# Shorter start-up and drain for the graph-attention kernel: split weight semaphores, earlier Q/K projections, tail work spread over Activation, Vector and Pool

A Trainium2 kernel in raw Bass, reviewed for correctness before it was run.

## The reference

~~~python
import numpy as np
import jax
import jax.numpy as jnp
def _softmax(x, axis=-1):
    return jax.nn.softmax(x, axis=axis)
def _gelu(x):
    return jax.nn.gelu(x, approximate=True)
def _silu(x):
    return jax.nn.silu(x)
def _sigmoid(x):
    return jax.nn.sigmoid(x)
def _layernorm(x, axis=-1, eps=1e-05):
    m = jnp.mean(x, axis=axis, keepdims=True)
    v = jnp.var(x, axis=axis, keepdims=True)
    return (x - m) / jnp.sqrt(v + eps)
def _scatter_add(tgt, idx, src, axis=0):
    return tgt.at[idx].add(src)
def _segment_sum(src, seg, n):
    return jax.ops.segment_sum(src, seg, n)
kernel_name = 'mk_adj_resnorm_d1_adj_r2_34e60a'
def setup_inputs(seed: int=0):
    np.random.seed(seed)
    _w = jnp.asarray
    def _rec_inputs():
        import jax
        import jax.numpy as jnp
        _gk = jax.random.key(seed)
        x = -0.0002928 + 1 * jax.random.normal(jax.random.fold_in(_gk, 1), (16, 512, 256), jnp.float32)
        _a = jax.random.bernoulli(jax.random.fold_in(_gk, 2), 0.00390625, (16, 512, 512))
        _a = jnp.logical_or(_a, jnp.swapaxes(_a, -1, -2))
        _a = jnp.logical_or(_a, jnp.eye(512, dtype=bool))
        adj = _a.astype(jnp.int32)
        return (x, adj)
    x, adj = _rec_inputs()
    def _L0_gnn_setup():
        import jax, jax.numpy as jnp
        import numpy as np
        B, N, D = (8, 512, 256)
        NH = 8
        DK = D // NH
        key = jax.random.key(seed)
        ks = jax.random.split(key, 6)
        x = jax.random.normal(ks[0], (B, N, D), dtype=jnp.float32)
        adj = jax.random.randint(ks[1], (B, N, N), 0, 2, dtype=jnp.int32)
        adj = jnp.maximum(adj, jnp.eye(N, dtype=jnp.int32)[None])
        s = 1.0 / np.sqrt(D)
        Wq = jax.random.normal(ks[2], (D, D), dtype=jnp.float32) * s
        Wk = jax.random.normal(ks[3], (D, D), dtype=jnp.float32) * s
        Wv = jax.random.normal(ks[4], (D, D), dtype=jnp.float32) * s
        Wo = jax.random.normal(ks[5], (D, D), dtype=jnp.float32) * s
        return {'x': x, 'adj': adj, 'Wq': Wq, 'Wk': Wk, 'Wv': Wv, 'Wo': Wo}
    _L0_gnn_all = _L0_gnn_setup()
    _L0_gnn_in = {k: v for k, v in _L0_gnn_all.items() if k in ('Wq', 'Wk', 'Wv', 'Wo')}
    del _L0_gnn_all
    return {'x': x, 'adj': adj, 'L0_gnn_Wq': _L0_gnn_in['Wq'], 'L0_gnn_Wk': _L0_gnn_in['Wk'], 'L0_gnn_Wv': _L0_gnn_in['Wv'], 'L0_gnn_Wo': _L0_gnn_in['Wo']}
def reference(x, adj, L0_gnn_Wq, L0_gnn_Wk, L0_gnn_Wv, L0_gnn_Wo):
    import jax
    import jax.numpy as jnp
    def _L0_gnn_ref(x, adj, Wq, Wk, Wv, Wo):
        import jax, jax.numpy as jnp
        import numpy as np
        B, N, D = (8, 512, 256)
        NH = 8
        DK = D // NH
        b, n, d = x.shape
        sqrt_dk = jnp.asarray(np.sqrt(DK), dtype=x.dtype)
        def heads(t):
            return t.reshape(b, n, NH, DK).transpose(0, 2, 1, 3)
        q = heads(x @ Wq)
        k = heads(x @ Wk)
        v = heads(x @ Wv)
        scores = jnp.einsum('bhnd,bhmd->bhnm', q, k) / sqrt_dk
        mask = adj.astype(bool)[:, None]
        scores = jnp.where(mask, scores, -jnp.inf)
        attn = jax.nn.softmax(scores, axis=-1)
        out = jnp.einsum('bhnm,bhmd->bhnd', attn, v)
        out = out.transpose(0, 2, 1, 3).reshape(b, n, d)
        return jax.nn.relu(out) @ Wo
    x = _layernorm(x + _L0_gnn_ref(x, adj, L0_gnn_Wq, L0_gnn_Wk, L0_gnn_Wv, L0_gnn_Wo), axis=-1)
    return x
_drawn_inputs = setup_inputs
def setup_inputs(seed=0):
    import zlib
    import numpy as np
    out = dict(_drawn_inputs(seed))
    spreads = {}
    factors = {}
    for name, (base, spread) in spreads.items():
        noise = np.random.default_rng([zlib.crc32(name.encode()), seed]).standard_normal(out[name].shape)
        drawn = base * np.exp(spread * noise) if base else spread * noise
        out[name] = jnp.asarray(drawn.astype(out[name].dtype))
    for name, factor in factors.items():
        out[name] = (out[name] * factor).astype(out[name].dtype)
    return out
~~~

## The kernel before

This version passed the check below.

~~~python
from contextlib import ExitStack
import numpy as np
import concourse.bass as bass
from concourse import mybir
F32 = mybir.dt.float32
F32R = mybir.dt.float32r
BF16 = mybir.dt.bfloat16
I32 = mybir.dt.int32
ALU = mybir.AluOpType
ACT = mybir.ActivationFunctionType
P = 128
NEG_EDGE = 1.0e30
EPS = 1e-5
def build(nc, x, adj, wq, wk, wv, wo, out):
    B, N, D = x.shape
    NH, DK = 8, D // 8
    NT = N // P
    DT = D // P
    HG = P // DK
    NG = NH // HG
    GS = NT * HG
    STEPS = NG * GS
    AHEAD = 3
    SCALE = -1.0 / float(np.sqrt(DK))
    assert (NT, DT, HG, NG) == (4, 2, 4, 2)
    x_d = x.rearrange("b (t p) d -> b p t d", p=P)
    adj_d = adj.rearrange("b (t p) m -> b p t m", p=P)
    out_d = out.rearrange("b (t p) d -> b p t d", p=P)
    with ExitStack() as ctx:
        def sb(name, shape, dt=F32):
            return ctx.enter_context(nc.sbuf_tensor(name, shape, dt))
        def sem(name):
            return ctx.enter_context(nc.semaphore(name))
        def psum(name, shape):
            return ctx.enter_context(nc.psum_tensor(name, shape, F32))
        ident = sb("ident", [P, P])
        w_in = sb("w_in", [P, 4, DT, D])
        w_hi = sb("w_hi", [P, 4, DT, D], F32R)
        w_lo = sb("w_lo", [P, 4, DT, D], F32R)
        x_in = sb("x_in", [P, NT, D])
        x_res = sb("x_res", [P, NT, D])
        adj_in = sb("adj_in", [P, NT, N], I32)
        mask = sb("mask", [P, NT, N], BF16)
        xt_hi = sb("xt_hi", [P, DT, N], F32R)
        xt_lo = sb("xt_lo", [P, DT, N], F32R)
        qk_parts = sb("qk_parts", [P, 4, N], F32R)
        HIGH, LOW = (1, 2), (0, 3)
        stacks = sb("stacks", [3 * DK, 2, NH, N], F32R)
        v_sb = sb("v_sb", [P, NT, D])
        masked_sc = sb("masked_sc", [P, 4, N])
        row_min = sb("row_min", [P, STEPS])
        probs = sb("probs", [P, 4, N])
        den = sb("den", [P, NG, GS])
        rden = sb("rden", [P, NG, GS])
        rden_x = sb("rden_x", [P, NG, GS, DK])
        rden_t = sb("rden_t", [P, N])
        probs_t = [sb(f"probs_t{g}", [P, HG, NT, N]) for g in range(NG)]
        relu_t = sb("relu_t", [P, NG, N])
        relu_hi = sb("relu_hi", [P, NG, N], F32R)
        relu_lo = sb("relu_lo", [P, NG, N], F32R)
        z = sb("z", [P, NT, D])
        stats = sb("stats", [P, NT, 6])
        mean_var = sb("mean_var", [P, NT, 2])
        var_eps = sb("var_eps", [P, NT])
        rstd = sb("rstd", [P, NT])
        minus_half = sb("minus_half", [P, NT])
        out_sb = sb("out_sb", [P, NT, D])
        sc_ps = psum("sc_ps", [P, 2, N])
        tr_ps = psum("tr_ps", [P, 2, N])
        av_ps = psum("av_ps", [P, NG, N])
        work_ps = psum("work_ps", [P, 2, N])
        s_const = sem("s_const")
        s_w = sem("s_w")
        s_whi = sem("s_whi")
        s_wlo = sem("s_wlo")
        s_x = sem("s_x")
        s_xres = sem("s_xres")
        s_adj = sem("s_adj")
        s_mask = sem("s_mask")
        s_stack = [sem(f"s_stack{h}") for h in range(HG)]
        s_scored = sem("s_scored")
        s_masked = sem("s_masked")
        s_exped = sem("s_exped")
        s_turned = sem("s_turned")
        s_copied_a = sem("s_copied_a")
        s_copied_v = sem("s_copied_v")
        s_av = sem("s_av")
        s_recip = sem("s_recip")
        s_rdx = sem("s_rdx")
        s_rd = sem("s_rd")
        s_rdc = sem("s_rdc")
        s_relu = sem("s_relu")
        s_rhi = sem("s_rhi")
        s_rlo = sem("s_rlo")
        s_xt = sem("s_xt")
        s_xhi = sem("s_xhi")
        s_xlo = sem("s_xlo")
        s_qk = sem("s_qk")
        s_qkhi = sem("s_qkhi")
        s_qklo = sem("s_qklo")
        s_v = sem("s_v")
        s_vc = sem("s_vc")
        s_y = sem("s_y")
        s_z = sem("s_z")
        s_stats = sem("s_stats")
        s_aggr = sem("s_aggr")
        s_ve = sem("s_ve")
        s_rstd = sem("s_rstd")
        s_norm = sem("s_norm")
        s_out = sem("s_out")
        STACKED = 3 * 16
        block = ctx.enter_context(nc.Block())
        def over_batches(eng, batch):
            batch(0, True, False)
            batch(1, False, False)
            with eng.Fori(2, B - 1) as b:
                batch(b, False, False)
            batch(B - 1, False, True)
        def start_met(instruction):
            return instruction.wait_op(s_const, 1, "sem-ge")
        @block.sync
        def _(sp):
            def load_x(b):
                sp.dma_start(x_in[:], x_d[b]).then_inc(s_x, 16)
            def load_adj(b):
                sp.dma_start(adj_in[:], adj_d[b]).then_inc(s_adj, 16)
            def stack(g):
                pairs = (slice(1, 3), slice(1, 4, 2), slice(0, 3, 2))
                for h in range(HG):
                    for r, parts in enumerate(pairs):
                        sp.dma_start(stacks[r * DK:(r + 1) * DK, :, HG * g + h, :].bitcast(F32),
                                     qk_parts[h * DK:(h + 1) * DK, parts, :].bitcast(F32)
                                     ).then_inc(s_stack[h], 16)
            def stack_g0(b):
                sp.wait_ge(s_qklo, 4 * b + 2)
                stack(0)
            load_x(0)
            for i, w in enumerate((wq, wk, wv, wo)):
                sp.dma_start(w_in[:, i], w.rearrange("(c p) n -> p c n", p=P)).then_inc(s_w, 16)
            load_adj(0)
            stack_g0(0)
            def batch(b, first, last):
                if not last:
                    sp.wait_ge(s_xt, 2 * b + 2)
                    load_x(b + 1)
                    sp.wait_ge(s_mask, NT * b + NT)
                    load_adj(b + 1)
                sp.wait_ge(s_qklo, 4 * b + 4)
                stack(1)
                if not first:
                    sp.wait_ge(s_z, 2 * (b - 1))
                    sp.dma_start(x_res[:], x_d[b - 1]).then_inc(s_xres, 16)
                if not last:
                    stack_g0(b + 1)
                if not first:
                    sp.wait_ge(s_norm, NT * b)
                    sp.dma_start(out_d[b - 1], out_sb[:]).then_inc(s_out, 16)
            over_batches(sp, batch)
            sp.wait_ge(s_z, 2 * (B - 1))
            sp.dma_start(x_res[:], x_d[B - 1]).then_inc(s_xres, 16)
            sp.wait_ge(s_norm, NT * B)
            sp.dma_start(out_d[B - 1], out_sb[:]).then_inc(s_out, 16)
            sp.wait_ge(s_out, 16 * B)
        @block.tensor
        def _(pe):
            def scores(b, s):
                g, t, h = s // GS, s % GS // HG, s % HG
                if t == 0:
                    pe.wait_ge(s_stack[h], STACKED * (2 * b + g + 1))
                if not (isinstance(b, int) and b == 0 and s < 2):
                    pe.wait_ge(s_masked, STEPS * b + s - 1)
                pe.matmul(sc_ps[:, s % 2, :], stacks[:, 0, HG * g + h, t * P:(t + 1) * P],
                          stacks[:, 1, HG * g + h, :], start=True, stop=True).then_inc(s_scored, 1)
            def turn(b, s):
                if not (isinstance(b, int) and b == 0 and s < 2):
                    pe.wait_ge(s_copied_a if s % 2 == 0 else s_copied_v, STEPS // 2 * b + s // 2)
                pe.wait_ge(s_exped, STEPS * b + s + 1)
                for m in range(NT):
                    last = pe.transpose(tr_ps[:, s % 2, m * P:(m + 1) * P],
                                        probs[:, s % 4, m * P:(m + 1) * P], ident[:])
                last.then_inc(s_turned, 1)
            def turn_x(b, c):
                if c == 0:
                    pe.wait_ge(s_x, 16 * (b + 1))
                for t in range(NT):
                    last = pe.transpose(work_ps[:, 1 - c, t * P:(t + 1) * P],
                                        x_in[:, t, c * P:(c + 1) * P], ident[:])
                last.then_inc(s_xt, 1)
            def project_qk(which, g, bank, c):
                for n, (wp, xp) in enumerate(((w_hi, xt_hi), (w_hi, xt_lo), (w_lo, xt_hi))):
                    last = pe.matmul(work_ps[:, bank, :], wp[:, which, c, g * P:(g + 1) * P], xp[:, c, :],
                                     start=(c == 0 and n == 0), stop=(c == DT - 1 and n == 2))
                if c == DT - 1:
                    last.then_inc(s_qk, 1)
            def project_v(half, bank, i):
                t = 2 * half + i
                n = 0
                for c in range(DT):
                    for xp, wp in ((xt_hi, w_hi), (xt_lo, w_hi), (xt_hi, w_lo)):
                        last = pe.matmul(work_ps[:, bank, i * D:(i + 1) * D], xp[:, c, t * P:(t + 1) * P],
                                         wp[:, 2, c, :], start=(n == 0), stop=(n == 3 * DT - 1))
                        n += 1
                if i == 1:
                    last.then_inc(s_v, 1)
            def turn_rden(g, bank):
                for t in range(NT):
                    r = rden_x[:, g, t * HG:(t + 1) * HG, :].rearrange("p h d -> p (h d)")
                    last = pe.transpose(work_ps[:, bank, t * P:(t + 1) * P], r, ident[:])
                last.then_inc(s_rd, 1)
            def attend(g, m):
                for h in range(HG):
                    c0 = (HG * g + h) * DK
                    last = pe.matmul(av_ps[h * DK:(h + 1) * DK, g, :], v_sb[:, m, c0:c0 + DK],
                                     probs_t[g][:, h, m, :], start=(m == 0), stop=(m == NT - 1))
                if m == NT - 1:
                    last.then_inc(s_av, 1)
            def project_out(t):
                i, n = t % 2, 0
                for g in range(NG):
                    for rp, wp in ((relu_hi, w_hi), (relu_hi, w_lo), (relu_lo, w_hi)):
                        last = pe.matmul(av_ps[:, t // 2, i * D:(i + 1) * D], rp[:, g, t * P:(t + 1) * P],
                                         wp[:, 3, g, :], start=(n == 0), stop=(n == 3 * NG - 1))
                        n += 1
                if i == 1:
                    last.then_inc(s_y, 1)
            def all_copied(b):
                pe.wait_ge(s_copied_a, STEPS // 2 * b)
                pe.wait_ge(s_copied_v, STEPS // 2 * b)
            pe.wait_ge(s_const, 2)
            turn_x(0, 0)
            turn_x(0, 1)
            pe.wait_ge(s_wlo, 4)
            pe.wait_ge(s_xhi, 2)
            pe.wait_ge(s_xlo, 2)
            for c in range(DT):
                project_qk(0, 0, 1, c)
            for c in range(DT):
                project_qk(1, 0, 0, c)
            for s in range(AHEAD):
                scores(0, s)
            def batch(b, first, last):
                for s in range(STEPS):
                    ahead = s + AHEAD
                    if ahead < STEPS:
                        scores(b, ahead)
                    elif not last:
                        scores(b + 1, ahead - STEPS)
                    turn(b, s)
                    if s == 0:
                        if first:
                            pe.wait_ge(s_qklo, 2)
                        else:
                            pe.wait_ge(s_rdc, 2 * b - 1)
                        project_qk(0, 1, 0, 0)
                    if s == 1:
                        project_qk(0, 1, 0, 1)
                    if s == 2:
                        project_qk(1, 1, 1, 0)
                    if s == 3:
                        project_qk(1, 1, 1, 1)
                    if s in (4, 5, 6, 8) and not first:
                        if s == 4:
                            all_copied(b)
                            pe.wait_ge(s_z, 2 * b - 2)
                        attend(1, (4, 5, 6, 8).index(s))
                    if s == 7 and not first:
                        pe.wait_ge(s_rdx, 2 * b)
                        pe.wait_ge(s_qklo, 4 * b + 3)
                        turn_rden(1, 0)
                    if s == 9:
                        pe.wait_ge(s_qklo, 4 * b + 4)
                        project_v(0, 1, 0)
                    if s == 10:
                        project_v(0, 1, 1)
                    if s == 11:
                        if first:
                            pe.wait_ge(s_qklo, 3)
                        else:
                            pe.wait_ge(s_rdc, 2 * b)
                        project_v(1, 0, 0)
                    if s == 12:
                        project_v(1, 0, 1)
                    if s == 13 and not last:
                        pe.wait_ge(s_vc, 2 * b + 1)
                        turn_x(b + 1, 0)
                    if s == 14 and not last:
                        pe.wait_ge(s_vc, 2 * b + 2)
                        turn_x(b + 1, 1)
                    if s == 15 and not first:
                        pe.wait_ge(s_rlo, 2 * b)
                        project_out(0)
                    if s == 16 and not first:
                        project_out(1)
                    if s == 17 and not last:
                        pe.wait_ge(s_xhi, 2 * b + 4)
                        pe.wait_ge(s_xlo, 2 * b + 4)
                        project_qk(0, 0, 1, 0)
                    if s == 18 and not last:
                        project_qk(0, 0, 1, 1)
                    if s == 19 and not last:
                        project_qk(1, 0, 0, 0)
                    if s == 20 and not last:
                        project_qk(1, 0, 0, 1)
                    if s in (22, 24, 26, 28):
                        if s == 22:
                            pe.wait_ge(s_copied_a, STEPS // 2 * b + GS // 2)
                            pe.wait_ge(s_copied_v, STEPS // 2 * b + GS // 2)
                            pe.wait_ge(s_vc, 2 * b + 2)
                            if not first:
                                pe.wait_ge(s_z, 2 * b - 1)
                        attend(0, (s - 22) // 2)
                    if s == 21:
                        pe.wait_ge(s_rdx, 2 * b + 1)
                        if not last:
                            pe.wait_ge(s_qklo, 4 * b + 5)
                        turn_rden(0, 1)
                    if s == 23 and not first:
                        project_out(2)
                    if s == 25 and not first:
                        project_out(3)
            over_batches(pe, batch)
            all_copied(B)
            pe.wait_ge(s_z, 2 * (B - 1))
            for m in range(NT):
                attend(1, m)
            pe.wait_ge(s_rdx, 2 * B)
            turn_rden(1, 0)
            pe.wait_ge(s_rlo, 2 * B)
            for t in range(NT):
                project_out(t)
        @block.scalar
        def _(act):
            def exp(b, s, first):
                g = s // GS
                if not first and s % GS == 0:
                    act.wait_ge(s_recip, 2 * b - 1 + g)
                if not (first and s < 4):
                    act.wait_ge(s_turned, STEPS * b + s - 3)
                act.wait_ge(s_masked, STEPS * b + s + 1)
                act.activation(probs[:, s % 4, :], masked_sc[:, s % 4, :], ACT.Exp,
                               bias=row_min[:, s:s + 1], scale=-1.0,
                               accum_out=den[:, g, s % GS:s % GS + 1]).then_inc(s_exped, 1)
            def copy_turned(b, s, first):
                g, t, h = s // GS, s % GS // HG, s % HG
                if s % GS == 0 and not first:
                    act.wait_ge(s_av, 2 * b - 1 + g)
                act.wait_ge(s_turned, STEPS * b + s + 1)
                act.copy(probs_t[g][:, h, :, t * P:(t + 1) * P],
                         tr_ps[:, s % 2, :].rearrange("p (m n) -> p m n", m=NT)).then_inc(s_copied_a, 1)
            def high_x(b, c):
                act.wait_ge(s_xt, 2 * b + c + 1)
                act.copy(xt_hi[:, c, :], work_ps[:, 1 - c, :]).then_inc(s_xhi, 1)
            def high_qk(b, which, g, bank):
                act.wait_ge(s_qk, 4 * b + 2 * g + which + 1)
                act.copy(qk_parts[:, HIGH[which], :], work_ps[:, bank, :]).then_inc(s_qkhi, 1)
            def copy_v(b, half, bank, first):
                if not first:
                    act.wait_ge(s_av, 2 * b)
                act.wait_ge(s_v, 2 * b + half + 1)
                act.copy(v_sb[:, 2 * half:2 * half + 2, :].rearrange("p t d -> p (t d)"),
                         work_ps[:, bank, :]).then_inc(s_vc, 1)
            def copy_rden(n, bank):
                act.wait_ge(s_relu, n)
                act.wait_ge(s_rd, n + 1)
                act.copy(rden_t[:], work_ps[:, bank, :]).then_inc(s_rdc, 1)
            high_x(0, 0)
            high_x(0, 1)
            high_qk(0, 0, 0, 1)
            high_qk(0, 1, 0, 0)
            def batch(b, first, last):
                for s in range(STEPS):
                    exp(b, s, first)
                    if s == 0 and not first:
                        copy_turned(b - 1, STEPS - 2, False)
                    if s % 2 == 0 and s >= 2:
                        copy_turned(b, s - 2, first)
                    if s == 3:
                        high_qk(b, 0, 1, 0)
                    if s == 5:
                        high_qk(b, 1, 1, 1)
                    if s == 10 and not first:
                        copy_rden(2 * b - 1, 0)
                    if s == 12:
                        copy_v(b, 0, 1, first)
                    if s == 14:
                        copy_v(b, 1, 0, first)
                    if s == 15 and not last:
                        high_x(b + 1, 0)
                    if s == 16 and not last:
                        high_x(b + 1, 1)
                    if s == 20 and not last:
                        high_qk(b + 1, 0, 0, 1)
                    if s == 22 and not last:
                        high_qk(b + 1, 1, 0, 0)
                    if s == 24:
                        copy_rden(2 * b, 1)
            over_batches(act, batch)
            copy_turned(B - 1, STEPS - 2, False)
            copy_rden(2 * B - 1, 0)
        @block.vector
        def _(dve):
            def mask_and_min(b, s, first):
                g, t = s // GS, s % GS // HG
                if g == 0 and s % HG == 0:
                    dve.wait_ge(s_mask, NT * b + t + 1)
                if not (first and s < 4):
                    dve.wait_ge(s_exped, STEPS * b + s - 3)
                dve.wait_ge(s_scored, STEPS * b + s + 1)
                start_met(dve.tensor_tensor_reduce(
                    masked_sc[:, s % 4, :], sc_ps[:, s % 2, :], mask[:, t, :], 1.0, 3.0e38,
                    ALU.add, ALU.min, row_min[:, s:s + 1])).then_inc(s_masked, 1)
            def copy_turned(b, s, first):
                g, t, h = s // GS, s % GS // HG, s % HG
                if s % GS == 1 and not first:
                    dve.wait_ge(s_av, 2 * b - 1 + g)
                dve.wait_ge(s_turned, STEPS * b + s + 1)
                dve.tensor_copy(probs_t[g][:, h, :, t * P:(t + 1) * P],
                                tr_ps[:, s % 2, :].rearrange("p (m n) -> p m n", m=NT)).then_inc(s_copied_v, 1)
            def low_x(b, c):
                dve.wait_ge(s_xhi, 2 * b + c + 1)
                dve.tensor_tensor(xt_lo[:, c, :], work_ps[:, 1 - c, :],
                                  xt_hi[:, c, :].bitcast(F32), ALU.subtract).then_inc(s_xlo, 1)
            def low_qk(b, which, g, bank):
                dve.wait_ge(s_qkhi, 4 * b + 2 * g + which + 1)
                dve.tensor_tensor(qk_parts[:, LOW[which], :], work_ps[:, bank, :],
                                  qk_parts[:, HIGH[which], :].bitcast(F32), ALU.subtract).then_inc(s_qklo, 1)
            def invert(b, g, first):
                if not first:
                    dve.wait_ge(s_rdx, 2 * b - 1 + g)
                dve.wait_ge(s_exped, STEPS * b + GS * (g + 1))
                dve.reciprocal(rden[:, g, :], den[:, g, :]).then_inc(s_recip, 1)
            def relu(b, g, first):
                dve.wait_ge(s_rdc, 2 * b + g + 1)
                dve.wait_ge(s_av, 2 * b + g + 1)
                if not first:
                    dve.wait_ge(s_rlo, 2 * b - 1 + g)
                dve.scalar_tensor_tensor(out=relu_t[:, g, :], in0=av_ps[:, g, :], scalar=0.0, in1=rden_t[:],
                                         op0=ALU.max, op1=ALU.mult).then_inc(s_relu, 1)
            def add_residual(b, half):
                two = slice(2 * half, 2 * half + 2)
                if half == 0:
                    dve.wait_ge(s_xres, 16 * (b + 1))
                    dve.wait_ge(s_norm, NT * b)
                dve.wait_ge(s_y, 2 * b + half + 1)
                dve.tensor_tensor(z[:, two, :], av_ps[:, half, :].rearrange("p (t d) -> p t d", t=2),
                                  x_res[:, two, :], ALU.add).then_inc(s_z, 1)
            def node_stats(b, t):
                dve.wait_ge(s_z, 2 * b + t // 2 + 1)
                dve.bn_stats(stats[:, t, :], z[:, t, :]).then_inc(s_stats, 1)
            def node_mean_var(b):
                for t in range(NT):
                    dve.wait_ge(s_stats, NT * b + t + 1)
                    start_met(dve.bn_aggr(mean_var[:, t, :], stats[:, t, :])).then_inc(s_aggr, 1)
            dve.wait_ge(s_w, 4 * 16)
            for i, c in enumerate((SCALE, 1.0, 1.0, 1.0)):
                dve.tensor_scalar(w_hi[:, i], w_in[:, i], c, None, ALU.mult).then_inc(s_whi, 1)
            for i, c in enumerate((SCALE, 1.0, 1.0, 1.0)):
                dve.wait_ge(s_whi, i + 1)
                dve.scalar_tensor_tensor(out=w_lo[:, i], in0=w_in[:, i], scalar=c,
                                         in1=w_hi[:, i].bitcast(F32), op0=ALU.mult,
                                         op1=ALU.subtract).then_inc(s_wlo, 1)
            low_x(0, 0)
            low_x(0, 1)
            low_qk(0, 0, 0, 1)
            low_qk(0, 1, 0, 0)
            def batch(b, first, last):
                for s in range(STEPS):
                    mask_and_min(b, s, first)
                    if s in (0, 2) and not first:
                        copy_turned(b - 1, STEPS - 3 + s, False)
                    if s % 2 == 0 and s >= 4:
                        copy_turned(b, s - 3, first)
                    if s == 1 and not first:
                        invert(b - 1, 1, False)
                    if s == 4:
                        low_qk(b, 0, 1, 0)
                    if s == 6:
                        low_qk(b, 1, 1, 1)
                    if s == 12 and not first:
                        relu(b - 1, 1, False)
                    if s == 17:
                        invert(b, 0, first)
                        if not last:
                            low_x(b + 1, 0)
                    if s == 18 and not last:
                        low_x(b + 1, 1)
                    if s == 20 and not first:
                        add_residual(b - 1, 0)
                    if s == 21 and not last:
                        low_qk(b + 1, 0, 0, 1)
                    if s == 23 and not last:
                        low_qk(b + 1, 1, 0, 0)
                    if s in (25, 26) and not first:
                        node_stats(b - 1, s - 25)
                    if s == 28 and not first:
                        add_residual(b - 1, 1)
                    if s in (29, 30) and not first:
                        node_stats(b - 1, s - 27)
                    if s == 31:
                        if not first:
                            node_mean_var(b - 1)
                        relu(b, 0, first)
            over_batches(dve, batch)
            for s in (STEPS - 3, STEPS - 1):
                copy_turned(B - 1, s, False)
            invert(B - 1, 1, False)
            relu(B - 1, 1, False)
            for half in range(2):
                add_residual(B - 1, half)
            for t in range(NT):
                node_stats(B - 1, t)
            node_mean_var(B - 1)
        @block.gpsimd
        def _(pool):
            pool.memset(ident[:], 0.0).then_inc(s_const, 1)
            pool.wait_ge(s_const, 1)
            pool.affine_select(out=ident[:], in_=ident[:], compare_op=ALU.not_equal, fill=1.0, base=0,
                               pattern=[[-1, P]], channel_multiplier=1).then_inc(s_const, 1)
            pool.memset(minus_half[:], -0.5).then_inc(s_const, 1)
            def make_mask(b, t, first):
                if t == 0:
                    pool.wait_ge(s_adj, 16 * (b + 1))
                if not first:
                    pool.wait_ge(s_masked, STEPS * (b - 1) + GS + HG * (t + 1))
                start_met(pool.tensor_scalar(mask[:, t, :], adj_in[:, t, :], 0.0, NEG_EDGE, ALU.is_equal,
                                             ALU.mult)).then_inc(s_mask, 1)
            def spread_rden(b, g, first):
                if not first:
                    pool.wait_ge(s_rd, 2 * b - 1 + g)
                pool.wait_ge(s_recip, 2 * b + g + 1)
                start_met(pool.tensor_copy(rden_x[:, g], rden[:, g, :].unsqueeze(2).broadcast_to([P, GS, DK]))
                          ).then_inc(s_rdx, 1)
            def split_relu(b, g, first):
                if not first:
                    pool.wait_ge(s_y, 2 * b)
                pool.wait_ge(s_relu, 2 * b + g + 1)
                start_met(pool.tensor_copy(relu_hi[:, g, :], relu_t[:, g, :])).then_inc(s_rhi, 1)
                pool.wait_ge(s_rhi, 2 * b + g + 1)
                pool.tensor_tensor(relu_lo[:, g, :], relu_t[:, g, :], relu_hi[:, g, :].bitcast(F32),
                                   ALU.subtract).then_inc(s_rlo, 1)
            def normalise(b, first):
                pool.wait_ge(s_aggr, NT * (b + 1))
                start_met(pool.tensor_scalar(var_eps[:], mean_var[:, :, 1], EPS, None, ALU.add)).then_inc(s_ve, 1)
                pool.wait_ge(s_ve, b + 1)
                pool.tensor_tensor(rstd[:], var_eps[:], minus_half[:], ALU.pow).then_inc(s_rstd, 1)
                pool.wait_ge(s_rstd, b + 1)
                if not first:
                    pool.wait_ge(s_out, 16 * b)
                for t in range(NT):
                    start_met(pool.tensor_scalar(out_sb[:, t, :], z[:, t, :], mean_var[:, t, 0:1],
                                                 rstd[:, t:t + 1], ALU.subtract, ALU.mult)).then_inc(s_norm, 1)
            for t in range(NT):
                make_mask(0, t, True)
            pool.wait_ge(s_const, 3)
            def batch(b, first, last):
                if not first:
                    spread_rden(b - 1, 1, False)
                    split_relu(b - 1, 0, False)
                    split_relu(b - 1, 1, False)
                spread_rden(b, 0, first)
                if not last:
                    for t in range(NT):
                        make_mask(b + 1, t, False)
                if not first:
                    normalise(b - 1, False)
            over_batches(pool, batch)
            spread_rden(B - 1, 1, False)
            split_relu(B - 1, 0, False)
            split_relu(B - 1, 1, False)
            normalise(B - 1, False)
_INS = ["x", "adj", "L0_gnn_Wq", "L0_gnn_Wk", "L0_gnn_Wv", "L0_gnn_Wo"]
def kernel(**inputs):
    import numpy as _np
    import concourse.bacc as _bacc
    from concourse import mybir as _mybir
    from concourse.bass_utils import run_bass_kernel_spmd as _run
    nc = _bacc.Bacc("TRN2", target_bir_lowering=False, num_devices=1)
    arrays, args = {}, []
    for name in _INS:
        a = _np.ascontiguousarray(inputs[name])
        arrays[f"in_{name}"] = a
        args.append(nc.dram_tensor(f"in_{name}", a.shape, _mybir.dt.from_np(a.dtype), kind="ExternalInput").ap())
    shape = inputs["x"].shape
    o = nc.dram_tensor("out_0", shape, _mybir.dt.float32, kind="ExternalOutput").ap()
    build(nc, *args, o)
    r = _run(nc, [arrays], core_ids=[0])
    return r.results[0]["out_0"]
~~~

## The change

The change shortens the two ends of the batch pipeline. At the start, each weight gets its own semaphore, and the first Q and K projections begin once the operands of each partial product are ready; the group-1 projections of batch 0 move into the prologue. At the end, the last batch's reciprocal spread, ReLU split and normalisation leave Pool for Activation and Vector, `project_out(0)` is split by group, and the last store goes out in two halves. In the steady state, `relu` of group 0 moves from step 31 to step 3 of the next batch.

~~~diff
--- before.py
+++ after.py
@@ -69,9 +69,9 @@
         tr_ps = psum("tr_ps", [P, 2, N])
         av_ps = psum("av_ps", [P, NG, N])
         work_ps = psum("work_ps", [P, 2, N])
         s_const = sem("s_const")
-        s_w = sem("s_w")
+        s_w = [sem(f"s_w{i}") for i in range(4)]
         s_whi = sem("s_whi")
         s_wlo = sem("s_wlo")
         s_x = sem("s_x")
         s_xres = sem("s_xres")
@@ -133,12 +133,16 @@
                                      ).then_inc(s_stack[h], 16)
             def stack_g0(b):
                 sp.wait_ge(s_qklo, 4 * b + 2)
                 stack(0)
+            def load_w(i, w):
+                sp.dma_start(w_in[:, i], w.rearrange("(c p) n -> p c n", p=P)).then_inc(s_w[i], 16)
             load_x(0)
-            for i, w in enumerate((wq, wk, wv, wo)):
-                sp.dma_start(w_in[:, i], w.rearrange("(c p) n -> p c n", p=P)).then_inc(s_w, 16)
+            load_w(0, wq)
+            load_w(1, wk)
             load_adj(0)
+            load_w(2, wv)
+            load_w(3, wo)
             stack_g0(0)
             def batch(b, first, last):
                 if not last:
                     sp.wait_ge(s_xt, 2 * b + 2)
@@ -157,11 +161,13 @@
                     sp.dma_start(out_d[b - 1], out_sb[:]).then_inc(s_out, 16)
             over_batches(sp, batch)
             sp.wait_ge(s_z, 2 * (B - 1))
             sp.dma_start(x_res[:], x_d[B - 1]).then_inc(s_xres, 16)
-            sp.wait_ge(s_norm, NT * B)
-            sp.dma_start(out_d[B - 1], out_sb[:]).then_inc(s_out, 16)
-            sp.wait_ge(s_out, 16 * B)
+            for half in range(2):
+                two = slice(2 * half, 2 * half + 2)
+                sp.wait_ge(s_norm, NT * (B - 1) + 2 * half + 2)
+                sp.dma_start(out_d[B - 1, :, two], out_sb[:, two]).then_inc(s_out, 16)
+            sp.wait_ge(s_out, 16 * (B + 1))
         @block.tensor
         def _(pe):
             def scores(b, s):
                 g, t, h = s // GS, s % GS // HG, s % HG
@@ -191,8 +197,15 @@
                     last = pe.matmul(work_ps[:, bank, :], wp[:, which, c, g * P:(g + 1) * P], xp[:, c, :],
                                      start=(c == 0 and n == 0), stop=(c == DT - 1 and n == 2))
                 if c == DT - 1:
                     last.then_inc(s_qk, 1)
+            def project_qk_first(which, bank):
+                for n, (wp, xp) in enumerate(((w_hi, xt_hi), (w_lo, xt_hi), (w_hi, xt_lo))):
+                    pe.wait_ge((s_whi, s_wlo, s_xlo)[n], (which + 1, which + 1, DT)[n])
+                    for c in range(DT):
+                        last = pe.matmul(work_ps[:, bank, :], wp[:, which, c, :P], xp[:, c, :],
+                                         start=(c == 0 and n == 0), stop=(c == DT - 1 and n == 2))
+                last.then_inc(s_qk, 1)
             def project_v(half, bank, i):
                 t = 2 * half + i
                 n = 0
                 for c in range(DT):
@@ -213,51 +226,49 @@
                     last = pe.matmul(av_ps[h * DK:(h + 1) * DK, g, :], v_sb[:, m, c0:c0 + DK],
                                      probs_t[g][:, h, m, :], start=(m == 0), stop=(m == NT - 1))
                 if m == NT - 1:
                     last.then_inc(s_av, 1)
-            def project_out(t):
-                i, n = t % 2, 0
-                for g in range(NG):
-                    for rp, wp in ((relu_hi, w_hi), (relu_hi, w_lo), (relu_lo, w_hi)):
+            def project_out(t, groups=range(NG)):
+                i = t % 2
+                for g in groups:
+                    for n, (rp, wp) in enumerate(((relu_hi, w_hi), (relu_hi, w_lo), (relu_lo, w_hi))):
                         last = pe.matmul(av_ps[:, t // 2, i * D:(i + 1) * D], rp[:, g, t * P:(t + 1) * P],
-                                         wp[:, 3, g, :], start=(n == 0), stop=(n == 3 * NG - 1))
-                        n += 1
-                if i == 1:
+                                         wp[:, 3, g, :], start=(g == 0 and n == 0),
+                                         stop=(g == NG - 1 and n == 2))
+                if i == 1 and NG - 1 in groups:
                     last.then_inc(s_y, 1)
             def all_copied(b):
                 pe.wait_ge(s_copied_a, STEPS // 2 * b)
                 pe.wait_ge(s_copied_v, STEPS // 2 * b)
             pe.wait_ge(s_const, 2)
             turn_x(0, 0)
             turn_x(0, 1)
-            pe.wait_ge(s_wlo, 4)
             pe.wait_ge(s_xhi, 2)
-            pe.wait_ge(s_xlo, 2)
+            project_qk_first(0, 1)
+            project_qk_first(1, 0)
+            pe.wait_ge(s_qklo, 2)
             for c in range(DT):
-                project_qk(0, 0, 1, c)
-            for c in range(DT):
-                project_qk(1, 0, 0, c)
+                project_qk(0, 1, 0, c)
             for s in range(AHEAD):
                 scores(0, s)
+                if s < DT:
+                    project_qk(1, 1, 1, s)
             def batch(b, first, last):
                 for s in range(STEPS):
                     ahead = s + AHEAD
                     if ahead < STEPS:
                         scores(b, ahead)
                     elif not last:
                         scores(b + 1, ahead - STEPS)
                     turn(b, s)
-                    if s == 0:
-                        if first:
-                            pe.wait_ge(s_qklo, 2)
-                        else:
-                            pe.wait_ge(s_rdc, 2 * b - 1)
+                    if s == 0 and not first:
+                        pe.wait_ge(s_rdc, 2 * b - 1)
                         project_qk(0, 1, 0, 0)
-                    if s == 1:
+                    if s == 1 and not first:
                         project_qk(0, 1, 0, 1)
-                    if s == 2:
+                    if s == 2 and not first:
                         project_qk(1, 1, 1, 0)
-                    if s == 3:
+                    if s == 3 and not first:
                         project_qk(1, 1, 1, 1)
                     if s in (4, 5, 6, 8) and not first:
                         if s == 4:
                             all_copied(b)
@@ -267,8 +278,10 @@
                         pe.wait_ge(s_rdx, 2 * b)
                         pe.wait_ge(s_qklo, 4 * b + 3)
                         turn_rden(1, 0)
                     if s == 9:
+                        if first:
+                            pe.wait_ge(s_wlo, 4)
                         pe.wait_ge(s_qklo, 4 * b + 4)
                         project_v(0, 1, 0)
                     if s == 10:
                         project_v(0, 1, 1)
@@ -307,9 +320,9 @@
                             pe.wait_ge(s_copied_v, STEPS // 2 * b + GS // 2)
                             pe.wait_ge(s_vc, 2 * b + 2)
                             if not first:
                                 pe.wait_ge(s_z, 2 * b - 1)
-                        attend(0, (s - 22) // 2)
+                        attend(0, (22, 24, 26, 28).index(s))
                     if s == 21:
                         pe.wait_ge(s_rdx, 2 * b + 1)
                         if not last:
                             pe.wait_ge(s_qklo, 4 * b + 5)
@@ -320,14 +333,19 @@
                         project_out(3)
             over_batches(pe, batch)
             all_copied(B)
             pe.wait_ge(s_z, 2 * (B - 1))
-            for m in range(NT):
-                attend(1, m)
+            attend(1, 0)
+            attend(1, 1)
             pe.wait_ge(s_rdx, 2 * B)
             turn_rden(1, 0)
+            attend(1, 2)
+            attend(1, 3)
+            pe.wait_ge(s_rlo, 2 * B - 1)
+            project_out(0, (0,))
             pe.wait_ge(s_rlo, 2 * B)
-            for t in range(NT):
+            project_out(0, (1,))
+            for t in range(1, NT):
                 project_out(t)
         @block.scalar
         def _(act):
             def exp(b, s, first):
@@ -362,8 +380,12 @@
             def copy_rden(n, bank):
                 act.wait_ge(s_relu, n)
                 act.wait_ge(s_rd, n + 1)
                 act.copy(rden_t[:], work_ps[:, bank, :]).then_inc(s_rdc, 1)
+            def high_relu(g):
+                act.wait_ge(s_y, 2 * (B - 1))
+                act.wait_ge(s_relu, 2 * (B - 1) + g + 1)
+                act.copy(relu_hi[:, g, :], relu_t[:, g, :]).then_inc(s_rhi, 1)
             high_x(0, 0)
             high_x(0, 1)
             high_qk(0, 0, 0, 1)
             high_qk(0, 1, 0, 0)
@@ -395,9 +417,11 @@
                     if s == 24:
                         copy_rden(2 * b, 1)
             over_batches(act, batch)
             copy_turned(B - 1, STEPS - 2, False)
+            high_relu(0)
             copy_rden(2 * B - 1, 0)
+            high_relu(1)
         @block.vector
         def _(dve):
             def mask_and_min(b, s, first):
                 g, t = s // GS, s % GS // HG
@@ -450,20 +474,39 @@
             def node_mean_var(b):
                 for t in range(NT):
                     dve.wait_ge(s_stats, NT * b + t + 1)
                     start_met(dve.bn_aggr(mean_var[:, t, :], stats[:, t, :])).then_inc(s_aggr, 1)
-            dve.wait_ge(s_w, 4 * 16)
-            for i, c in enumerate((SCALE, 1.0, 1.0, 1.0)):
+            def split_w(i):
+                c = SCALE if i == 0 else 1.0
+                dve.wait_ge(s_w[i], 16)
                 dve.tensor_scalar(w_hi[:, i], w_in[:, i], c, None, ALU.mult).then_inc(s_whi, 1)
-            for i, c in enumerate((SCALE, 1.0, 1.0, 1.0)):
                 dve.wait_ge(s_whi, i + 1)
                 dve.scalar_tensor_tensor(out=w_lo[:, i], in0=w_in[:, i], scalar=c,
                                          in1=w_hi[:, i].bitcast(F32), op0=ALU.mult,
                                          op1=ALU.subtract).then_inc(s_wlo, 1)
+            def spread_rden():
+                dve.wait_ge(s_rd, 2 * (B - 1))
+                dve.wait_ge(s_recip, 2 * B)
+                dve.tensor_copy(rden_x[:, 1], rden[:, 1, :].unsqueeze(2).broadcast_to([P, GS, DK])
+                                ).then_inc(s_rdx, 1)
+            def low_relu(g):
+                dve.wait_ge(s_rhi, 2 * (B - 1) + g + 1)
+                dve.tensor_tensor(relu_lo[:, g, :], relu_t[:, g, :], relu_hi[:, g, :].bitcast(F32),
+                                  ALU.subtract).then_inc(s_rlo, 1)
+            def normalise_last():
+                dve.wait_ge(s_rstd, B)
+                dve.wait_ge(s_out, 16 * (B - 1))
+                for t in range(NT):
+                    dve.tensor_scalar(out_sb[:, t, :], z[:, t, :], mean_var[:, t, 0:1], rstd[:, t:t + 1],
+                                      ALU.subtract, ALU.mult).then_inc(s_norm, 1)
+            split_w(0)
+            split_w(1)
             low_x(0, 0)
             low_x(0, 1)
             low_qk(0, 0, 0, 1)
             low_qk(0, 1, 0, 0)
+            split_w(2)
+            split_w(3)
             def batch(b, first, last):
                 for s in range(STEPS):
                     mask_and_min(b, s, first)
                     if s in (0, 2) and not first:
@@ -471,46 +514,55 @@
                     if s % 2 == 0 and s >= 4:
                         copy_turned(b, s - 3, first)
                     if s == 1 and not first:
                         invert(b - 1, 1, False)
+                    if s == 3 and not first:
+                        relu(b - 1, 0, isinstance(b, int) and b == 1)
                     if s == 4:
                         low_qk(b, 0, 1, 0)
                     if s == 6:
                         low_qk(b, 1, 1, 1)
                     if s == 12 and not first:
                         relu(b - 1, 1, False)
                     if s == 17:
                         invert(b, 0, first)
-                        if not last:
-                            low_x(b + 1, 0)
+                    if s == 17 and not last:
+                        low_x(b + 1, 0)
                     if s == 18 and not last:
                         low_x(b + 1, 1)
                     if s == 20 and not first:
                         add_residual(b - 1, 0)
                     if s == 21 and not last:
                         low_qk(b + 1, 0, 0, 1)
                     if s == 23 and not last:
                         low_qk(b + 1, 1, 0, 0)
-                    if s in (25, 26) and not first:
-                        node_stats(b - 1, s - 25)
+                    if s == 25 and not first:
+                        node_stats(b - 1, 0)
+                    if s == 26 and not first:
+                        node_stats(b - 1, 1)
                     if s == 28 and not first:
                         add_residual(b - 1, 1)
-                    if s in (29, 30) and not first:
-                        node_stats(b - 1, s - 27)
-                    if s == 31:
-                        if not first:
-                            node_mean_var(b - 1)
-                        relu(b, 0, first)
+                    if s == 29 and not first:
+                        node_stats(b - 1, 2)
+                    if s == 30 and not first:
+                        node_stats(b - 1, 3)
+                    if s == 31 and not first:
+                        node_mean_var(b - 1)
             over_batches(dve, batch)
-            for s in (STEPS - 3, STEPS - 1):
-                copy_turned(B - 1, s, False)
+            copy_turned(B - 1, STEPS - 3, False)
+            relu(B - 1, 0, False)
             invert(B - 1, 1, False)
+            spread_rden()
+            copy_turned(B - 1, STEPS - 1, False)
+            low_relu(0)
             relu(B - 1, 1, False)
+            low_relu(1)
             for half in range(2):
                 add_residual(B - 1, half)
-            for t in range(NT):
-                node_stats(B - 1, t)
+                node_stats(B - 1, 2 * half)
+                node_stats(B - 1, 2 * half + 1)
             node_mean_var(B - 1)
+            normalise_last()
         @block.gpsimd
         def _(pool):
             pool.memset(ident[:], 0.0).then_inc(s_const, 1)
             pool.wait_ge(s_const, 1)
@@ -537,15 +589,16 @@
                 start_met(pool.tensor_copy(relu_hi[:, g, :], relu_t[:, g, :])).then_inc(s_rhi, 1)
                 pool.wait_ge(s_rhi, 2 * b + g + 1)
                 pool.tensor_tensor(relu_lo[:, g, :], relu_t[:, g, :], relu_hi[:, g, :].bitcast(F32),
                                    ALU.subtract).then_inc(s_rlo, 1)
-            def normalise(b, first):
+            def invert_std(b):
                 pool.wait_ge(s_aggr, NT * (b + 1))
                 start_met(pool.tensor_scalar(var_eps[:], mean_var[:, :, 1], EPS, None, ALU.add)).then_inc(s_ve, 1)
                 pool.wait_ge(s_ve, b + 1)
                 pool.tensor_tensor(rstd[:], var_eps[:], minus_half[:], ALU.pow).then_inc(s_rstd, 1)
+            def normalise(b):
                 pool.wait_ge(s_rstd, b + 1)
-                if not first:
+                if not (isinstance(b, int) and b == 0):
                     pool.wait_ge(s_out, 16 * b)
                 for t in range(NT):
                     start_met(pool.tensor_scalar(out_sb[:, t, :], z[:, t, :], mean_var[:, t, 0:1],
                                                  rstd[:, t:t + 1], ALU.subtract, ALU.mult)).then_inc(s_norm, 1)
@@ -554,21 +607,19 @@
             pool.wait_ge(s_const, 3)
             def batch(b, first, last):
                 if not first:
                     spread_rden(b - 1, 1, False)
-                    split_relu(b - 1, 0, False)
+                    split_relu(b - 1, 0, isinstance(b, int) and b == 1)
                     split_relu(b - 1, 1, False)
                 spread_rden(b, 0, first)
                 if not last:
                     for t in range(NT):
                         make_mask(b + 1, t, False)
                 if not first:
-                    normalise(b - 1, False)
+                    invert_std(b - 1)
+                    normalise(b - 1)
             over_batches(pool, batch)
-            spread_rden(B - 1, 1, False)
-            split_relu(B - 1, 0, False)
-            split_relu(B - 1, 1, False)
-            normalise(B - 1, False)
+            invert_std(B - 1)
 _INS = ["x", "adj", "L0_gnn_Wq", "L0_gnn_Wk", "L0_gnn_Wv", "L0_gnn_Wo"]
 def kernel(**inputs):
     import numpy as _np
     import concourse.bacc as _bacc
~~~

## The check

The check is the build for the chip, then a run in the instruction-level simulator with its race detector on. The run must end, and the outputs must be finite and agree with the reference within bounds. The ways it can end:

A. it passes
B. a data race: two accesses to the same memory (SBUF, PSUM or DRAM) that nothing orders, a PSUM bank conflict among them
C. a semaphore race: a wait that different increments can meet, or an increment or clear that is not ordered with a wait and can change what the wait sees
D. deadlock or hang: instructions wait on each other for ever, whether the build finds the cycle, the simulator stops, or the run times out
E. NaN or inf turns up in an output or on the way
F. wrong values: finite, but they differ from the reference by more than the check allows
G. a read of memory that was never written or still holds another tile's data, or an access out of bounds
H. the build refuses the kernel: no space, an operand or instruction that the hardware rules do not allow, or a check of the builder such as low-precision accumulation
I. the chip stops the program with an error

## The review, before the run

**Start-up and `work_ps` (least trust).** `turn_x(0, 0)` transposes into `work_ps[:, 1 - c]`, which is bank 1, and `turn_x(0, 1)` into bank 0. Each bank has two readers: `high_x` on Activation, then `low_x` on Vector, which computes `xt_lo[:, c, :]` from `work_ps[:, 1 - c, :]` minus `xt_hi`. Bank 1 is therefore free only at `s_xlo >= 1`.

The old code waited for `s_wlo` 4, `s_xhi` 2 and `s_xlo` 2 before any projection. The new code waits for `s_xhi` 2 and calls `project_qk_first(0, 1)`, which writes bank 1. Its waits are `(s_whi, s_wlo, s_xlo)[n]` against `(which + 1, which + 1, DT)[n]`. At n=0 that is only `s_whi >= 1`. The wait on `s_xlo >= 2` comes at n=2, after four matmuls have already gone into bank 1.

That wait protects `xt_lo` as an operand. Nothing protects the transposed x still lying in the destination bank.

Vector's order makes the overlap almost certain:
- `split_w(0)` raises `s_whi` to 1 with its first instruction.
- Vector then computes `w_lo[0]`, waits for `s_w[1]`, and runs both halves of `split_w(1)`.
- Only after that does `low_x(0, 0)` run.

PE needs only `s_whi` 1 and Activation's two copies, so its `start=True` matmul overwrites bank 1 while Vector's read is pending. No semaphore path runs from `low_x(0, 0)` to that matmul. It is an unordered PE write against a Vector read of the same PSUM bytes, and a possible bank collision. Without a detector, `xt_lo[:, 0]` would hold a partial Q product minus `xt_hi`.

The steady state does not have this hole: step 17 waits for both `s_xhi` and `s_xlo` at `2 * b + 4` before `project_qk(0, 0, 1, 0)`. `project_qk_first(1, 0)` is also safe, since it follows the first call's `s_xlo >= 2`.

**Rest of the prologue.** `s_qklo >= 2` frees both banks before the hoisted group-1 projections. `high_qk(0, 0, 1, 0)` overwrites `qk_parts` after `exp` of steps 0–3, which implies all four `s_stack` waits, so the stacking DMAs have finished. `project_v` waits for `s_wlo` 4 in batch 0.

**Moved `relu`.** `relu(b-1, 0)` at step 3 waits for `s_rdc` and `s_av` at 2b-1. `av_ps` bank 0 is next written by `project_out(0)` at step 15, behind `s_rlo >= 2b`. `copy_rden(2b-1, 0)` at step 10 waits for `s_relu >= 2b-1`, so `rden_t` is safe and no cycle forms.

**Semaphores with a second incrementing engine in the tail.**
- `s_rdx`: Pool reaches 2B-1. Vector's increment follows `relu(B-1, 0)`, whose `s_rdc` 2B-1 depends on that count. Safe.
- `s_rhi`, `s_rlo`: Pool reaches 2(B-1). Activation's `high_relu` waits for `s_y` 2(B-1), which follows all of Pool's increments; Vector's `low_relu` follows `s_rhi`. Safe.
- `s_norm`: Pool reaches 4(B-1). Vector first waits for `s_out` 16(B-1), which follows that count. Safe.
- `s_out`: 15 full stores plus two halves give 17·16 = 16(B+1) for B=16, matching the final wait.

**Tail reuse.** `rden_x[:, 1]` waits for `s_rd` 2(B-1), the previous transpose of that group. `relu_hi` waits for `s_y`. `out_sb` waits for the previous store. `project_out(0, (0,))` writes bank 0 after `s_rlo` 2B-1, while `attend(1, ...)` used bank 1. Start and stop flags still bracket one six-matmul sum.

**Deadlock, shapes, numerics.** The tail chain relu → high_relu → low_relu → project_out has no cycle. `out_d[B - 1, :, two]` and `out_sb[:, two]` are both [128, 2, 256]. Reordering the partial products is harmless numerically.

Chances: A 3%, B 91%, C 1%, D 1%, E 0.5%, F 2%, G 1%, H 0.3%, I 0.2%.

Forecast: B.

## The result

The version failed with a data race.

~~~text
PsumBankConflict: PSUM bank conflict (core 0): PE WRITE(work_ps) and the earlier DVE READ(work_ps) both use PSUM bank 7, partitions 0-31, and nothing orders them: the earlier instruction is DVE instruction #5 and engine PE is only synchronized with DVE instructions through #1. Two engines may not access one 2048-byte PSUM bank within the same 32-partition quadrant at the same time, reads included and whether or not their bytes overlap (here partitions 0-127 on DVE and 0-127 on PE): the bank is one single-ported RAM per partition and the hardware does not arbitrate. On trn2 the NEFF runs to completion and NRT reports TRAINIUM_NC_ERROR_TYPE_PSUM_COLLISION (NRT_EXEC_COMPLETED_WITH_ERR, code 1004), a colliding read can return corrupted data and a colliding Activation or DVE write is mostly dropped; measured for every pairing of a PE write, an Activation read or write and a DVE read or write in one block, clean across quadrants and across banks. Order the two with a semaphore wait, or put them on different banks. (neuron-cc's scheduler fences such pairs, in a pass concourse does not run; Tile serializes the accesses to each PSUM bank.)
Prior Instruction I-2740 : DVE TensorTensor wait:S[s_xhi]>=1 out=[dt.float32r@xt_lo_set:[[1024, 128], [1, 512]]] in=[dt.float32@work_ps_set+512:[[1024, 128], [1, 512]], dt.float32@xt_hi_set:[[1024, 128], [1, 512]]] op=AluOpType.subtract  update:S[s_xlo]++1
Current Instruction I-244 :  PE Matmult wait:S[s_whi]>=1 out=[dt.float32@work_ps_set+512:[[1024, 128], [1, 512]]] in=[dt.float32r@xt_hi_set:[[1024, 128], [1, 512]], dt.float32r@w_hi_set:[[2048, 128], [1, 128]]] start_tensor_calc=True stop_tensor_calc=False tile_size=(128, 128) tile_position=(0, 0) 
~~~

## The repair

A later version passed the same check. Against the failing version:

~~~diff
--- before.py
+++ after.py
@@ -110,6 +110,10 @@
         s_out = sem("s_out")
         STACKED = 3 * 16
         block = ctx.enter_context(nc.Block())
+        def xt_bank(b, c):
+            return tr_ps[:, c, :] if is_first(b) else work_ps[:, 1 - c, :]
+        def is_first(b):
+            return isinstance(b, int) and b == 0
         def over_batches(eng, batch):
             batch(0, True, False)
             batch(1, False, False)
@@ -173,12 +177,12 @@
                 g, t, h = s // GS, s % GS // HG, s % HG
                 if t == 0:
                     pe.wait_ge(s_stack[h], STACKED * (2 * b + g + 1))
-                if not (isinstance(b, int) and b == 0 and s < 2):
+                if not (is_first(b) and s < 2):
                     pe.wait_ge(s_masked, STEPS * b + s - 1)
                 pe.matmul(sc_ps[:, s % 2, :], stacks[:, 0, HG * g + h, t * P:(t + 1) * P],
                           stacks[:, 1, HG * g + h, :], start=True, stop=True).then_inc(s_scored, 1)
             def turn(b, s):
-                if not (isinstance(b, int) and b == 0 and s < 2):
+                if not (is_first(b) and s < 2):
                     pe.wait_ge(s_copied_a if s % 2 == 0 else s_copied_v, STEPS // 2 * b + s // 2)
                 pe.wait_ge(s_exped, STEPS * b + s + 1)
                 for m in range(NT):
@@ -189,7 +193,7 @@
                 if c == 0:
                     pe.wait_ge(s_x, 16 * (b + 1))
                 for t in range(NT):
-                    last = pe.transpose(work_ps[:, 1 - c, t * P:(t + 1) * P],
+                    last = pe.transpose(xt_bank(b, c)[:, t * P:(t + 1) * P],
                                         x_in[:, t, c * P:(c + 1) * P], ident[:])
                 last.then_inc(s_xt, 1)
             def project_qk(which, g, bank, c):
@@ -367,7 +371,7 @@
                          tr_ps[:, s % 2, :].rearrange("p (m n) -> p m n", m=NT)).then_inc(s_copied_a, 1)
             def high_x(b, c):
                 act.wait_ge(s_xt, 2 * b + c + 1)
-                act.copy(xt_hi[:, c, :], work_ps[:, 1 - c, :]).then_inc(s_xhi, 1)
+                act.copy(xt_hi[:, c, :], xt_bank(b, c)).then_inc(s_xhi, 1)
             def high_qk(b, which, g, bank):
                 act.wait_ge(s_qk, 4 * b + 2 * g + which + 1)
                 act.copy(qk_parts[:, HIGH[which], :], work_ps[:, bank, :]).then_inc(s_qkhi, 1)
@@ -442,7 +446,7 @@
                                 tr_ps[:, s % 2, :].rearrange("p (m n) -> p m n", m=NT)).then_inc(s_copied_v, 1)
             def low_x(b, c):
                 dve.wait_ge(s_xhi, 2 * b + c + 1)
-                dve.tensor_tensor(xt_lo[:, c, :], work_ps[:, 1 - c, :],
+                dve.tensor_tensor(xt_lo[:, c, :], xt_bank(b, c),
                                   xt_hi[:, c, :].bitcast(F32), ALU.subtract).then_inc(s_xlo, 1)
             def low_qk(b, which, g, bank):
                 dve.wait_ge(s_qkhi, 4 * b + 2 * g + which + 1)
@@ -453,10 +457,10 @@
                     dve.wait_ge(s_rdx, 2 * b - 1 + g)
                 dve.wait_ge(s_exped, STEPS * b + GS * (g + 1))
                 dve.reciprocal(rden[:, g, :], den[:, g, :]).then_inc(s_recip, 1)
-            def relu(b, g, first):
+            def relu(b, g):
                 dve.wait_ge(s_rdc, 2 * b + g + 1)
                 dve.wait_ge(s_av, 2 * b + g + 1)
-                if not first:
+                if not is_first(b):
                     dve.wait_ge(s_rlo, 2 * b - 1 + g)
                 dve.scalar_tensor_tensor(out=relu_t[:, g, :], in0=av_ps[:, g, :], scalar=0.0, in1=rden_t[:],
                                          op0=ALU.max, op1=ALU.mult).then_inc(s_relu, 1)
@@ -516,13 +520,13 @@
                     if s == 1 and not first:
                         invert(b - 1, 1, False)
                     if s == 3 and not first:
-                        relu(b - 1, 0, isinstance(b, int) and b == 1)
+                        relu(b - 1, 0)
                     if s == 4:
                         low_qk(b, 0, 1, 0)
                     if s == 6:
                         low_qk(b, 1, 1, 1)
                     if s == 12 and not first:
-                        relu(b - 1, 1, False)
+                        relu(b - 1, 1)
                     if s == 17:
                         invert(b, 0, first)
                     if s == 17 and not last:
@@ -549,12 +553,12 @@
                         node_mean_var(b - 1)
             over_batches(dve, batch)
             copy_turned(B - 1, STEPS - 3, False)
-            relu(B - 1, 0, False)
+            relu(B - 1, 0)
             invert(B - 1, 1, False)
             spread_rden()
             copy_turned(B - 1, STEPS - 1, False)
             low_relu(0)
-            relu(B - 1, 1, False)
+            relu(B - 1, 1)
             low_relu(1)
             for half in range(2):
                 add_residual(B - 1, half)
@@ -582,8 +586,8 @@
                 pool.wait_ge(s_recip, 2 * b + g + 1)
                 start_met(pool.tensor_copy(rden_x[:, g], rden[:, g, :].unsqueeze(2).broadcast_to([P, GS, DK]))
                           ).then_inc(s_rdx, 1)
-            def split_relu(b, g, first):
-                if not first:
+            def split_relu(b, g):
+                if not is_first(b):
                     pool.wait_ge(s_y, 2 * b)
                 pool.wait_ge(s_relu, 2 * b + g + 1)
                 start_met(pool.tensor_copy(relu_hi[:, g, :], relu_t[:, g, :])).then_inc(s_rhi, 1)
@@ -597,7 +601,7 @@
                 pool.tensor_tensor(rstd[:], var_eps[:], minus_half[:], ALU.pow).then_inc(s_rstd, 1)
             def normalise(b):
                 pool.wait_ge(s_rstd, b + 1)
-                if not (isinstance(b, int) and b == 0):
+                if not is_first(b):
                     pool.wait_ge(s_out, 16 * b)
                 for t in range(NT):
                     start_met(pool.tensor_scalar(out_sb[:, t, :], z[:, t, :], mean_var[:, t, 0:1],
@@ -608,8 +612,8 @@
             def batch(b, first, last):
                 if not first:
                     spread_rden(b - 1, 1, False)
-                    split_relu(b - 1, 0, isinstance(b, int) and b == 1)
-                    split_relu(b - 1, 1, False)
+                    split_relu(b - 1, 0)
+                    split_relu(b - 1, 1)
                 spread_rden(b, 0, first)
                 if not last:
                     for t in range(NT):
~~~

## Which parts matter

Each of these was run through the same check:

- only the part of the repair at lines 113 to 176 (from `def over_batches(eng, batch):`) of the failing version: failed with a data race, as before
- the repair without its part at lines 181 to 192 (from `if not (isinstance(b, int) and b == 0 and s < 2):`) of the failing version: read memory that it had not written, or went out of bounds ("RuntimeError: Attempt to read data for psum tensor tr_ps (id: 2) accessed memory that's uninitialized")
- the repair without its part at lines 585 to 612 (from `def split_relu(b, g, first):`) of the failing version: passed the check

## Why

**The fault.** In the failing version, batch 0's transposed x lies in `work_ps`. `turn_x(0, 0)` writes `work_ps[:, 1 - c, ...]`, which is bank 1 for c = 0. Two engines read that bank: Activation in `high_x(0, 0)`, then Vector in `low_x(0, 0)`, which subtracts `xt_hi` from `work_ps[:, 1 - c, :]`.

The first Q projection, `project_qk_first(0, 1)`, writes bank 1 as well. Before it PE runs `pe.wait_ge(s_xhi, 2)`, which covers only Activation's reads. Inside it, n = 0 waits for `s_whi` to reach `which + 1`, which is 1. The wait for `s_xlo` at `DT` comes at n = 2, after four matmuls into the bank. The old prologue waited for `s_xlo` 2 before any projection, which protected the bank as well as the operand `xt_lo`.

**The message.** Vector's program gives the numbers. `split_w(0)` issues two instructions, the first of which raises `s_whi` to 1. `split_w(1)` issues two more. The fifth is `low_x(0, 0)`. So "DVE instruction #5" is that read, and "only synchronized with DVE instructions through #1" is the `s_whi >= 1` wait.

The operands agree. Both instructions name `work_ps_set+512`, the start of bank 1 of `work_ps`. The PSUM tensors are declared as two banks each with `work_ps` last, so this is bank 7. The matmul has `start_tensor_calc=True`, so it is the one with c = 0 and n = 0. The two accesses share all 512 columns and not merely a bank.

**What repairs it.** `xt_bank` moves batch 0's transposed x to `tr_ps[:, c, :]`. The transposes in `turn_x` and the reads in `high_x` and `low_x` all use it. The first projections then write `work_ps` banks that nothing has used yet. This is a cure: the conflicting accesses no longer share memory.

The next writer of those `tr_ps` banks is `turn(0, 0)` or `turn(0, 1)`. PE has by then passed `s_xhi` 2 and the n = 2 wait for `s_xlo` 2, so both readers have finished. The full repair passed. Later batches keep `work_ps`, where step 17 waits for both semaphores.

**What the part runs show.** The part at lines 113 to 176 alone failed with a data race, as before: it defines `xt_bank`, but nothing calls it yet, so no data moves. Leaving out the part at 181 to 192 leaves PE transposing into `work_ps` while the readers look in `tr_ps`, hence the uninitialised read of `tr_ps`. Writer and readers have to move together.

**What has nothing to do with it.** Without the part at 585 to 612, the repair passed, so the `split_relu` edits and the `normalise` edit, which lies in the same range, are not needed. The `is_first` spelling in `scores`, `turn` and `normalise` states the same condition as before. The `relu` signature change drops only a wait for `s_rlo >= 0` for g = 1 of batch 0, which always held. The `turn` and `relu` edits were not run on their own.

A smaller repair would be `pe.wait_ge(s_xlo, 1)` before `project_qk_first(0, 1)` (not run). It would hold PE until `split_w(1)` and `low_x(0, 0)` are done and so give back part of the earlier start.

**Not settled.** The report lists the read as prior and the matmul as current. It does not show the overwrite happening first, nor what values would have come out.

## On a chip

Yes, whenever the timing lets the two meet: by the Trainium skill's PSUM page, a TensorE write and a VectorE read on one bank and quadrant at once raise `PSUM_COLLISION`, with status 1004 and mostly wrong data for the reader. By the code, a matmul landing before the read would also replace the transposed x, so `xt_lo[:, 0]` would hold a partial Q product minus `xt_hi`. No chip run is shown, so how often this would happen is open.

## The review in hindsight

The review named the fault and the letter. The deciding step was to separate the two roles of one wait: the `s_xlo` wait "protects `xt_lo` as an operand. Nothing protects the transposed x still lying in the destination bank." It then listed Vector's program order between the `s_whi` increment and `low_x(0, 0)`, which is the gap from #1 to #5 in the tool's message.

One claim went too far: "Vector's order makes the overlap almost certain." The code shows that nothing orders the two accesses. Which comes first also depends on when the weight loads finish and on instruction times, which were not worked out. The tool recorded the Vector read as the earlier access. The argument for a race needed only the missing order.

The places it called safe in the tail and in the moved `relu` remained in the repaired version, which passed.

## What to carry to other kernels

When a start-up wait is split or moved later so that an engine can begin sooner, ask what else the old wait protected. A wait that looks like an operand dependency may also be what frees the destination PSUM bank. For the first write into each bank, list every earlier reader on every engine and find the semaphore that covers each one. If the early start is wanted, moving the old contents to a bank that is idle then, writer and readers together, can replace the wait; check then that the new bank's earlier users are done before the move writes it, and that the next access to it from another engine is ordered after those readers.
